# A change to a kernel

A Trainium2 kernel in raw Bass. Each change is traced through the code before it is run; then its result is given, and at the end why.

## The inputs

From the reference program:

~~~python
kernel_name = 'mk_adaln_d1_jaxref_r8_2581e8'
~~~

The reference program's inputs, by name, type and shape:

~~~text
L0_attn_x: float32 [16, 512, 128]
L0_attn_Wq: float32 [128, 128]
L0_attn_bq: float32 [128]
L0_attn_Wk: float32 [128, 128]
L0_attn_bk: float32 [128]
L0_attn_Wv: float32 [128, 128]
L0_attn_bv: float32 [128]
L0_attn_Wo: float32 [128, 128]
L0_attn_bo: float32 [128]
L0_attn_ln_g: float32 [128]
L0_attn_ln_b: float32 [128]
L0_ffn_router_w: float32 [128, 8]
L0_ffn_w_in: float32 [8, 128, 128]
L0_ffn_b_in: float32 [8, 128]
L0_ffn_w_out: float32 [8, 128, 128]
L0_ffn_b_out: float32 [8, 128]
L0_c: float32 [16, 128]
L0_wmod: float32 [128, 768]
~~~

## The kernel

This version passes the check below. Parts that the changes do not touch are left out, as marked.

~~~python
from contextlib import ExitStack
import concourse.bass as bass
from concourse import mybir
F32 = mybir.dt.float32
F32R = mybir.dt.float32r
ALU = mybir.AluOpType
ACT = mybir.ActivationFunctionType
AX = mybir.AxisListType
P = 128
LN_EPS = 1e-5
GATE_MIN = 0.25
HEAD_DIM = 8
DMA = 16
def adaln_block(nc, x, Wq, bq, Wk, bk, Wv, bv, Wo, bo, ln_g, ln_b, router_w, w_in, b_in, w_out, b_out, c, wmod, out, gate_scratch, route_scratch):
    NB, NTOK, C = x.shape
    T = NTOK // P
    NE = router_w.shape[1]
    HEADS = C // HEAD_DIM
    NMOD = wmod.shape[1] // C
# ... lines 20 to 22 left out
    assert C == P and NTOK == 512 and NE == 8 and w_in.shape[2] == P and NMOD == 6
# ... lines 24 to 26 left out
    with ExitStack() as ctx:
        def sb(name, shape, dt=F32):
            return ctx.enter_context(nc.sbuf_tensor(name, shape, dt))
        def sem(name):
            return ctx.enter_context(nc.semaphore(name))
        ident = sb("ident", [P, P])
        ones_col = sb("ones_col", [P, 1])
        neg_half = sb("neg_half", [P, T])
# ... lines 35 to 43 left out
        NROW = NE + 3
        rows = sb("rows", [NROW, P])
        cols = sb("cols", [P, NROW])
# ... lines 47 to 53 left out
        win_lo = sb("win_lo", [P, NE, P], F32R)
        wout = sb("wout", [P, NE, P])
        bout_ld = sb("bout_ld", [P, P])
        bout_hi = sb("bout_hi", [P, P], F32R)
        bout_part = sb("bout_part", [P, P])
        bout_rows = sb("bout_rows", [P, P])
        bout = sb("bout", [P, T, P], F32R)
        low_row = sb("low_row", [P, 1])
        high_row = sb("high_row", [P, 1])
        row_chunk = sb("row_chunk", [P, T])
        c_sb = sb("c_sb", [NB, P])
        silu_c = sb("silu_c", [NB, P])
        silu_cT = sb("silu_cT", [P, NB])
        wmod_sb = sb("wmod_sb", [P, NMOD, P])
        modT = sb("modT", [P, NB, 4])
        gsign_b = sb("gsign_b", [NB, P])
        gabs_b = sb("gabs_b", [NB, P])
        gb_rows = sb("gb_rows", [NB, P])
        gsign_a = sb("gsign_a", [NB, P])
        gabs_a = sb("gabs_a", [NB, P])
        ga_rows = sb("ga_rows", [NB, 2, P])
        lnb_bc = sb("lnb_bc", [P, NB])
        attn_const = sb("attn_const", [NB, P])
        gates = sb("gates", [P, NB, 2, P])
        gb_bc = sb("gb_bc", [P, NB, P])
# ... lines 79 to 93 stand in the diff
        kinv = sb("kinv", [P, 1])
        ek = sb("ek", [P, T, P])
        qmax = sb("qmax", [P, T * HEADS])
        qs = sb("qs", [P, T * HEADS, HEAD_DIM])
        eq = sb("eq", [P, T * HEADS, HEAD_DIM])
        qsum = sb("qsum", [P, T * HEADS])
        qinv = sb("qinv", [P, T * HEADS])
        qn = sb("qn", [P, T * HEADS, HEAD_DIM])
        qT = sb("qT", [P, NTOK])
        v_sb = sb("v_sb", [P, T, P])
        s2T = sb("s2T", [P, P])
        sw_rhs = sb("sw_rhs", [P, 2, P])
# ... lines 106 to 131 stand in the diff
        gateT_r = sb("gateT_r", [P, 2, P], F32R)
        gate_bc = sb("gate_bc", [P, 2, NE, NTOK])
        u = sb("u", [P, U, NTOK])
        v = sb("v", [P, U, NTOK])
        yg = sb("yg", [P, T, P])
        pH = ctx.enter_context(nc.psum_tensor("pH", [P, 2, NTOK], F32))
        pC = ctx.enter_context(nc.psum_tensor("pC", [P, NTOK], F32))
        pY = ctx.enter_context(nc.psum_tensor("pY", [P, NTOK], F32))
        pB = ctx.enter_context(nc.psum_tensor("pB", [P, NTOK], F32))
        pQV = ctx.enter_context(nc.psum_tensor("pQV", [P, T, 2, P], F32))
        pA = ctx.enter_context(nc.psum_tensor("pA", [P, NTOK], F32))
        pQV_flat = pQV[:, :, :, :].rearrange("p t w c -> p (t w c)")
        pQT = pQV_flat[:, 0:NTOK]
        pS = pC[:, 0:P]
        pGT = pB[:, P:2 * P]
        pSW = pC[:, P:3 * P]
        s = {n: sem(n) for n in (
# ... lines 149 to 160 stand in the diff
            if not (isinstance(value, int) and value <= 0):
                eng.wait_ge(s[name], value)
        def mine(e):
            return [i for i in range(NE) if (i in ON_POOL) == (e in ON_POOL)]
        def weighed(b, e):
            if e < 0:
                b, e = b - 1, e + NE
            return "vp_done" if e in ON_POOL else "v_done", len(mine(e)) * b + mine(e).index(e) + 1
        def gates_here(b, e):
            return f"part{e * PARTS // NE}_{b % 2}", DMA * (b // 2 + 1)
        def has(n):
            return 0 <= n < NB
        block = ctx.enter_context(nc.Block())
        @block.sync
        def _(sp):
            sp.dma_start(x_all[:, 0, :, :], x_v[0]).then_inc(s["x_loaded"], DMA)
            for j, wt in enumerate((Wq, Wv, Wk, Wo)):
                sp.dma_start(w_nat[:, j, :], wt).then_inc(s["w_loaded"], DMA)
            sp.dma_start(bq_bc[:, :], bq.rearrange("(a n) -> a n", a=1).to_broadcast([P, P])).then_inc(s["bias_loaded"], DMA)
            sp.dma_start(bo_bc[:, :], bo.rearrange("(a n) -> a n", a=1).to_broadcast([NB, P])).then_inc(s["bias_loaded"], DMA)
            sp.dma_start(bv_bc[:, :], bv.rearrange("(a n) -> a n", a=1).to_broadcast([P, P])).then_inc(s["bias_loaded"], DMA)
            def load_experts():
                sp.dma_start(rw[:, :], router_w).then_inc(s["experts_loaded"], DMA)
                sp.dma_start(win[:, :, :], w_in.rearrange("e d h -> d e h")).then_inc(s["experts_loaded"], DMA)
                sp.dma_start(wout[:, :, :], w_out.rearrange("e h d -> h e d")).then_inc(s["experts_loaded"], DMA)
                for row in range(0, P, NE):
                    sp.dma_start(bout_ld[row:row + NE, :], b_out).then_inc(s["bout_loaded"], DMA)
            def spread_mod_gates():
# ... lines 189 to 191 left out
                sp.dma_start(gates[:, :, :, :].rearrange("p b w c -> p (b w c)"),
                             gate_scratch.rearrange("(a b) n -> a (b n)", a=1).to_broadcast([P, NB * 2 * P])).then_inc(s["gates_loaded"], DMA)
            def spread_moe_gates():
# ... lines 195 to 197 left out
                sp.dma_start(gb_bc[:, :, :].rearrange("p b c -> p (b c)"),
                             gb_scratch.rearrange("(a b) n -> a (b n)", a=1).to_broadcast([P, NB * P])).then_inc(s["gb_loaded"], DMA)
# ... lines 200 to 205 left out
            def store_gates(n):
                sp.wait_ge(s["gateT_ready"], n + 1)
# ... lines 208 to 211 left out
            def spread_gates(n):
# ... lines 213 to 215 left out
                for j in range(PARTS):
                    es = slice(j * NE // PARTS, (j + 1) * NE // PARTS)
                    sp.dma_start(gate_bc[:, n % 2, es, :].rearrange("p e n -> p (e n)"),
                                 route_scratch[n % 2, es, :].rearrange("(a e) n -> a (e n)", a=1).to_broadcast([P, NE // PARTS * NTOK])
# ... lines 220 to 227 left out
                    spread_gates(b + 2)
            load_x(1)
            load_experts()
            load_x(2)
            spread_mod_gates()
            load_x(3)
            spread_moe_gates()
            for b in range(-5, NB):
                step(b)
            sp.wait_ge(s["stored"], DMA * NB)
        @block.gpsimd
        def _(pool):
            pool.memset(neg_half[:, :], -0.5)
            pool.memset(ones_col[:, :], 1.0)
            pool.memset(ident[:, :], 0.0).then_inc(s["const_set"], 1)
            pool.wait_ge(s["const_set"], 1)
            pool.affine_select(out=ident[:, :], in_=ident[:, :], compare_op=ALU.not_equal, fill=1.0, base=0,
                               pattern=[[-1, P]], channel_multiplier=1).then_inc(s["const_ready"], 1)
            def masks():
                pool.memset(blockmask[:, :], 1.0).then_inc(s["const_set"], 1)
                pool.wait_ge(s["const_set"], 2)
                bm = blockmask[:, :].rearrange("p (h d) -> p h d", d=HEAD_DIM)
                pool.affine_select(out=bm, in_=bm, compare_op=ALU.is_ge, fill=0.0, base=0,
                                   pattern=[[-HEAD_DIM, HEADS], [0, HEAD_DIM]], channel_multiplier=1).then_inc(s["const_set"], 1)
# ... lines 252 to 258 stand in the diff
            def expert_parts():
# ... lines 260 to 268 stand in the diff
                                   gates[:, n, 1, :].unsqueeze(1).to_broadcast([P, T, P]), ALU.add).then_inc(s["xg_ready"], 1)
            def gated_weight(n):
# ... lines 271 to 279 stand in the diff
                pool.tensor_tensor(h2_lo[:, n % 2, :], h2[:, :], h2_hi[:, n % 2, :].bitcast(F32), ALU.subtract).then_inc(s["h2lo_ready"], 1)
            def weigh(b, e):
                pool.wait_ge(s["gelu_done"], NE * b + e + 1)
                pool.wait_ge(s[gates_here(b, e)[0]], gates_here(b, e)[1])
                w(pool, "mm2_done", NE * b + e - U + 1)
                pool.tensor_tensor(v[:, e % U, :], u[:, e % U, :], gate_bc[:, b % 2, e, :], ALU.mult).then_inc(s["vp_done"], 1)
            def residual2(n):
                pool.wait_ge(s["yg_ready"], n + 1)
                pool.tensor_tensor(x_all[:, n, :, :], x_all[:, n, :, :], yg[:, :, :], ALU.add).then_inc(s["out_ready"], 1)
            def h_low(n):
                pool.wait_ge(s["hhi_ready"], n + 1)
                w(pool, "kT_done", n)
# ... lines 292 to 300 stand in the diff
                if has(b + 4):
                    rstd_L(b + 4)
                if has(b + 2):
                    rstd_B(b + 2)
                if has(b + 1):
                    weigh(b + 1, 1)
                if b == -3:
                    masks()
                    gates_loaded()
                if has(b + 3):
                    gated_const(b + 3)
                if has(b):
                    residual2(b)
                if has(b + 1):
                    weigh(b + 1, 3)
                if b == -2:
                    expert_parts()
                if has(b + 2):
                    h2_low(b + 2)
                if has(b + 1):
                    weigh(b + 1, 5)
                if has(b + 3):
                    gated_weight(b + 3)
                    rstd_O(b + 3)
# ... lines 325 to 327 left out
        def _(act):
# ... lines 329 to 336 left out
            act.activation(wqv_hi[:, :, :].rearrange("p a c -> p (a c)"), pQT[:, 0:2 * P], ACT.Copy).then_inc(s["w_hi_ready"], 1)
            act.activation(wk_hi[:, :], pQT[:, 2 * P:3 * P], ACT.Copy).then_inc(s["w_hi_ready"], 1)
            act.activation(woT[:, :], pQT[:, 3 * P:4 * P], ACT.Copy).then_inc(s["w_hi_ready"], 1)
# ... lines 340 to 344 left out
            def h_evac(n):
                act.wait_ge(s["hT_done"], n + 1)
                w(act, "hlo_ready", n)
                w(act, "kT_done", n)
                w(act, "qv_done", n)
                act.activation(h[:, :], pA[:, :], ACT.Identity, bias=modT[:, n, 1:2], scale=modT[:, n, 0:1])
                act.activation(h_hi[:, :], pA[:, :], ACT.Identity, bias=modT[:, n, 1:2], scale=modT[:, n, 0:1]).then_inc(s["hhi_ready"], 1)
            def h2_evac(n):
                act.wait_ge(s["h2T_done"], n + 1)
                w(act, "h2lo_ready", n)
                w(act, "logits_done", n)
                w(act, "mm1_done", NE * (n - 1))
                act.activation(h2[:, :], pB[:, :], ACT.Identity, bias=modT[:, n, 3:4], scale=modT[:, n, 2:3])
                act.activation(h2_hi[:, n % 2, :], pB[:, :], ACT.Identity, bias=modT[:, n, 3:4], scale=modT[:, n, 2:3]).then_inc(s["h2hi_ready"], 1)
            def ln1_apply(n):
                act.wait_ge(s["nmr1_ready"], n + 1)
                w(act, "hT_done", n)
                for t in range(T):
                    act.activation(xn1[:, t, :], x_all[:, n, t, :], ACT.Identity, bias=nmr1[:, t:t + 1], scale=rstd1[:, t:t + 1]).then_inc(s["xn1_ready"], 1)
            def ln2_apply(n):
                act.wait_ge(s["nmr2_ready"], n + 1)
                w(act, "h2T_done", n)
                for t in range(T):
                    act.activation(xn2[:, t, :], x_all[:, n, t, :], ACT.Identity, bias=nmr2[:, t:t + 1], scale=rstd2[:, t:t + 1]).then_inc(s["xn2_ready"], 1)
            def exp_k(n):
                act.wait_ge(s["kshift_ready"], n + 1)
                w(act, "ekT_done", n)
                w(act, "kinv_ready", n)
                act.activation(ekT[:, :], pA[:, :], ACT.Exp, bias=kshift[:, 0:1], accum_out=ksum[:, :]).then_inc(s["ek_exp"], 1)
            def exp_q(n):
                act.wait_ge(s["qs_ready"], n + 1)
                w(act, "qn_ready", n)
                act.activation(eq[:, :, :], qs[:, :, :], ACT.Exp).then_inc(s["eq_ready"], 1)
            def exp_router(n):
                act.wait_ge(s["lshift_ready"], n + 1)
                w(act, "gate2_ready", n)
                act.activation(elg[:, :, :], lshift[:, :, :], ACT.Exp).then_inc(s["elg_ready"], 1)
            def ek_evac(n):
                act.wait_ge(s["ekT_done"], n + 1)
                w(act, "state_done", n)
                act.activation(ek[:, :, :].rearrange("p t c -> p (t c)"), pA[:, :], ACT.Copy).then_inc(s["ek_ready"], 1)
            def qT_evac(n):
                act.wait_ge(s["qT_done"], n + 1)
                w(act, "cen_done", n)
                w(act, "proj_done", n)
                act.activation(qT[:, :], pQT, ACT.Copy).then_inc(s["qT_ready"], 1)
            def sw_evac(n):
                act.wait_ge(s["sw_done"], n + 1)
                act.wait_ge(s["kinv_ready"], n + 1)
                w(act, "cen_done", n)
                w(act, "proj_done", n)
                act.activation(sw[:, :, :].rearrange("p a c -> p (a c)"), pSW, ACT.Copy, scale=kinv[:, 0:1]).then_inc(s["sw_ready"], 1)
# ... lines 397 to 403 stand in the diff
                w(act, "gateTr_ready", n - 1)
                act.activation(gateT[:, n % 2, :], pGT, ACT.Copy).then_inc(s["gateT_ready"], 1)
            def gelu(b, e):
                act.wait_ge(s["mm1_done"], NE * b + e + 1)
                w(act, *weighed(b, e - U))
                act.activation(u[:, e % U, :], pH[:, e % 2, :], ACT.Gelu_apprx_tanh, bias=cols[:, e:e + 1]).then_inc(s["gelu_done"], 1)
            def step(b):
                if has(b + 1):
                    ln2_apply(b + 1)
                if has(b):
                    gelu(b, 5)
                if has(b + 2):
                    exp_k(b + 2)
                if b == -1:
                    expert_parts()
                if has(b + 1):
                    h2_evac(b + 1)
                if has(b + 2):
                    exp_q(b + 2)
                    ek_evac(b + 2)
                if has(b + 3):
                    ln1_apply(b + 3)
                if has(b + 1):
                    exp_router(b + 1)
# ... lines 428 to 451 left out
        def _(pe):
            mm = pe.matmul
            pe.wait_ge(s["const_ready"], 1)
# ... lines 455 to 457 left out
            for j in range(4):
                pe.transpose(pQT[:, j * P:(j + 1) * P], w_nat[:, j, :], ident[:, :]).then_inc(s["tr_w"], 1)
# ... lines 460 to 462 left out
            for i, j in enumerate((1, 0, 4, 3)):
                m = mm(pB[:, i * NB:(i + 1) * NB], wmod_sb[:, j, :], silu_cT[:, :], start=True, stop=True)
# ... lines 465 to 473 left out
            mm(pA[:, 0:P], cen[:, :], gain[:, :], start=True, stop=True).then_inc(s["mm_gain"], 1)
# ... lines 475 to 482 left out
            def hT(n):
                pe.wait_ge(s["xn1_ready"], T * (n + 1))
                w(pe, "ek_ready", n)
                for t in range(T):
                    i = pe.transpose(pA[:, t * P:(t + 1) * P], xn1[:, t, :], ident[:, :])
                i.then_inc(s["hT_done"], 1)
            def kT(n):
                pe.wait_ge(s["hlo_ready"], n + 1)
                mm(pA[:, :], wk_hi[:, :], h_hi[:, :], start=True, stop=False)
                mm(pA[:, :], wk_lo[:, :], h_hi[:, :], start=False, stop=False)
                mm(pA[:, :], wk_hi[:, :], h_lo[:, :], start=False, stop=True).then_inc(s["kT_done"], 1)
            def qv(n):
                pe.wait_ge(s["hlo_ready"], n + 1)
                w(pe, "sq_ready", n)
# ... lines 497 to 504 left out
                i.then_inc(s["qv_done"], 1)
            def ek_back(n):
                pe.wait_ge(s["ek_exp"], n + 1)
                for t in range(T):
                    i = pe.transpose(pA[:, t * P:(t + 1) * P], ekT[:, t * P:(t + 1) * P], ident[:, :])
                i.then_inc(s["ekT_done"], 1)
            def q_turn(n):
                pe.wait_ge(s["v_ready"], n + 1)
                pe.wait_ge(s["qn_ready"], n + 1)
                qf = qn[:, :, :].rearrange("p a d -> p (a d)")
                for t in range(T):
                    i = pe.transpose(pQT[:, t * P:(t + 1) * P], qf[:, t * P:(t + 1) * P], ident[:, :])
                i.then_inc(s["qT_done"], 1)
            def state(n):
                pe.wait_ge(s["v_ready"], n + 1)
                pe.wait_ge(s["ek_ready"], n + 1)
                w(pe, "x1_ready", T * n)
# ... lines 522 to 524 left out
            def state_weights(n):
                pe.wait_ge(s["s2T_ready"], n + 1)
                pe.wait_ge(s["wog_ready"], n + 1)
                mm(pSW, s2T[:, :], sw_rhs[:, :, :].rearrange("p a c -> p (a c)"), start=True, stop=True).then_inc(s["sw_done"], 1)
            def attend_centred(n):
                pe.wait_ge(s["sw_ready"], n + 1)
                pe.wait_ge(s["qT_ready"], n + 1)
                for t in range(T):
                    i = mm(pQT[:, t * P:(t + 1) * P], qT[:, t * P:(t + 1) * P], sw[:, 1, :], start=True, stop=True)
# ... lines 534 to 540 left out
            def h2T(n):
                pe.wait_ge(s["xn2_ready"], T * (n + 1))
                w(pe, "gateT_ready", n)
                for t in range(T):
                    i = pe.transpose(pB[:, t * P:(t + 1) * P], xn2[:, t, :], ident[:, :])
                i.then_inc(s["h2T_done"], 1)
            def logits(n):
                pe.wait_ge(s["h2hi_ready"], n + 1)
                for t in range(T):
                    i = mm(pB[:, t * NE:(t + 1) * NE], h2[:, t * P:(t + 1) * P], rw[:, :], start=True, stop=True)
                i.then_inc(s["logits_done"], 1)
            def gate_turn(n):
                pe.wait_ge(s["gate2_ready"], n + 1)
                pe.transpose(pGT, gate2[:, :, :, :].rearrange("p t k e -> p (t k e)"), ident[:, :]).then_inc(s["gateT_done"], 1)
            def hidden(b, e):
                pe.wait_ge(s["h2lo_ready"], b + 1)
# ... lines 557 to 561 left out
            def moe_bias(b):
                pe.wait_ge(s["gateTr_ready"], b + 1)
# ... lines 564 to 570 left out
            def step(b):
# ... lines 572 to 623 left out
                if has(b + 2):
                    logits(b + 2)
# ... lines 626 to 630 left out
        def _(dve):
            pmod = pB[:, 0:4 * NB].rearrange("p (i b) -> p i b", b=NB)
            def hold_gate(sign, mag, src, dst, done):
                dve.tensor_scalar(sign, src, 0.0, 2.0, ALU.is_ge, ALU.mult)
# ... lines 635 to 637 left out
                dve.scalar_tensor_tensor(out=mag, in0=mag, scalar=-1.0, in1=src, op0=ALU.mult, op1=ALU.max).then_inc(s["gate_steps"], 1)
# ... lines 639 to 643 left out
                dve.scalar_tensor_tensor(out=dst, in0=sign, scalar=-1.0, in1=mag, op0=ALU.add, op1=ALU.mult).then_inc(s[done], 1)
            hold_gate.count = 0
            def attention_parts():
# ... lines 647 to 649 left out
                dve.tensor_copy(cols[:, :], pC[:, 0:NROW]).then_inc(s["cols_ready"], 1)
                dve.wait_ge(s["cols_ready"], 1)
                dve.tensor_copy(lnb_bc[:, :], cols[:, NE + 2:NE + 3].to_broadcast([P, NB])).then_inc(s["cols_ready"], 1)
                dve.wait_ge(s["mm_mod"], 1)
                for i, plus in enumerate((1.0, 0.0, 1.0, 0.0)):
                    dve.tensor_scalar(modT[:, :, i], pmod[:, i, :], plus, None, ALU.add).then_inc(s["prep_mod"], 1)
                dve.wait_ge(s["w_hi_ready"], 3)
                dve.tensor_tensor(wqv_lo[:, :, :].rearrange("p a c -> p (a c)"), pQT[:, 0:2 * P],
                                  wqv_hi[:, :, :].rearrange("p a c -> p (a c)").bitcast(F32), ALU.subtract).then_inc(s["attn_w_ready"], 1)
                dve.tensor_tensor(wk_lo[:, :], pQT[:, 2 * P:3 * P], wk_hi[:, :].bitcast(F32), ALU.subtract).then_inc(s["attn_w_ready"], 1)
                dve.wait_ge(s["bias_loaded"], DMA * 3)
                dve.tensor_scalar(gain[:, :], woT[:, :], cols[:, NE + 1:NE + 2], None, ALU.mult).then_inc(s["gain_ready"], 1)
                dve.tensor_scalar(cen[:, :], ident[:, :], 1.0 / C, None, ALU.subtract).then_inc(s["cen_ready"], 1)
                dve.tensor_scalar(sw_rhs[:, 1, :], ident[:, :], 1.0 / C, None, ALU.subtract)
                dve.wait_ge(s["mm_gain"], 1)
                dve.tensor_copy(wo_gain[:, :], pA[:, 0:P]).then_inc(s["wo_gain_ready"], 1)
                dve.wait_ge(s["mm_ga"], 1)
                hold_gate(gsign_a[:, :], gabs_a[:, :], pY[0:NB, 0:P], ga_rows[:, 0, :], "ga_ready")
                dve.tensor_tensor(attn_const[:, :], pY[0:NB, P:2 * P], bo_bc[:, :], ALU.add).then_inc(s["ga_ready"], 1)
                dve.wait_ge(s["ga_ready"], 2)
                dve.tensor_tensor(ga_rows[:, 1, :], ga_rows[:, 0, :], attn_const[:, :], ALU.mult).then_inc(s["ga_ready"], 1)
                hold_gate(gsign_b[:, :], gabs_b[:, :], pY[0:NB, 2 * P:3 * P], gb_rows[:, :], "gb_ready")
            def state_parts():
                dve.wait_ge(s["const_ready"], 3)
                parity = ident[:, :].rearrange("p (a w e) -> p w a e", w=2, e=NE)
                dve.tensor_reduce(high_row[:, :], parity[:, 0, :, :], AX.XY, ALU.add)
                dve.tensor_reduce(low_row[:, :], parity[:, 1, :, :], AX.XY, ALU.add)
                dve.tensor_reduce(row_chunk[:, :], ident[:, :].rearrange("p (t k) -> p t k", t=T), AX.X, ALU.add)
            def expert_parts():
                dve.wait_ge(s["bout_loaded"], DMA * P // NE)
                dve.tensor_copy(bout_hi[:, :], bout_ld[:, :]).then_inc(s["bout_steps"], 1)
                dve.wait_ge(s["bout_steps"], 1)
                dve.tensor_tensor(bout_part[:, :], bout_ld[:, :], bout_hi[:, :].bitcast(F32), ALU.subtract).then_inc(s["bout_steps"], 1)
                dve.wait_ge(s["bout_steps"], 2)
                dve.tensor_scalar(bout_part[:, :], bout_part[:, :], low_row[:, 0:1], None, ALU.mult).then_inc(s["bout_steps"], 1)
                dve.wait_ge(s["bout_steps"], 3)
                dve.scalar_tensor_tensor(out=bout_rows[:, :], in0=bout_hi[:, :].bitcast(F32), scalar=high_row[:, 0:1],
                                         in1=bout_part[:, :], op0=ALU.mult, op1=ALU.add).then_inc(s["bout_steps"], 1)
                dve.wait_ge(s["bout_steps"], 4)
                for t in range(T):
                    i = dve.tensor_scalar(bout[:, t, :], bout_rows[:, :], row_chunk[:, t:t + 1], None, ALU.mult)
                i.then_inc(s["bout_ready"], 1)
            def ln1_stats(n):
                dve.wait_ge(s["x_loaded"], DMA * (n + 1))
                for t in range(T):
# ... lines 695 to 718 stand in the diff
                dve.tensor_tensor(qs[:, :, :].rearrange("p (t h) d -> p t (h d)", t=T), pQV[:, :, 0, :],
                                  bq_bc[:, :].unsqueeze(1).to_broadcast([P, T, P]), ALU.add).then_inc(s["qb_ready"], 1)
            def v_bias(n):
                dve.wait_ge(s["qv_done"], n + 1)
                w(dve, "state_done", n)
                dve.tensor_tensor(v_sb[:, :, :], pQV[:, :, 1, :], bv_bc[:, :].unsqueeze(1).to_broadcast([P, T, P]),
                                  ALU.add).then_inc(s["v_ready"], 1)
            def q_max(n):
                dve.wait_ge(s["qb_ready"], n + 1)
                dve.tensor_reduce(qmax[:, :], qs[:, :, :], AX.X, ALU.max).then_inc(s["qmax_done"], 1)
            def q_shift(n):
                dve.wait_ge(s["qmax_done"], n + 1)
                dve.tensor_tensor(qs[:, :, :], qs[:, :, :], qmax[:, :].unsqueeze(2).to_broadcast([P, T * HEADS, HEAD_DIM]),
                                  ALU.subtract).then_inc(s["qs_ready"], 1)
            def q_sum(n):
                dve.wait_ge(s["eq_ready"], n + 1)
                dve.tensor_reduce(qsum[:, :], eq[:, :, :], AX.X, ALU.add).then_inc(s["qsum_done"], 1)
            def q_inv(n):
                dve.wait_ge(s["qsum_done"], n + 1)
                dve.reciprocal(qinv[:, :], qsum[:, :]).then_inc(s["qinv_ready"], 1)
            def q_norm(n):
                dve.wait_ge(s["qinv_ready"], n + 1)
                w(dve, "qT_done", n)
                dve.tensor_tensor(qn[:, :, :], eq[:, :, :], qinv[:, :].unsqueeze(2).to_broadcast([P, T * HEADS, HEAD_DIM]),
                                   ALU.mult).then_inc(s["qn_ready"], 1)
            def k_inv(n):
                dve.wait_ge(s["ek_exp"], n + 1)
                w(dve, "sw_ready", n)
                dve.reciprocal(kinv[:, :], ksum[:, :]).then_inc(s["kinv_ready"], 1)
            def state_out(n):
                dve.wait_ge(s["state_done"], n + 1)
                w(dve, "sw_done", n)
# ... lines 751 to 760 stand in the diff
                dve.wait_ge(s["xg_ready"], n + 1)
                for t in range(T):
                    dve.scalar_tensor_tensor(out=x_all[:, n, t, :], in0=pC[:, t * P:(t + 1) * P], scalar=rstd_o[:, t:t + 1],
                                             in1=x_all[:, n, t, :], op0=ALU.mult, op1=ALU.add).then_inc(s["x1_ready"], 1)
            def ln2_stats(n):
                dve.wait_ge(s["x1_ready"], T * n + T)
                for t in range(T):
# ... lines 768 to 812 stand in the diff
                dve.wait_ge(s["gateT_ready"], n + 1)
                w(dve, "bias_done", n - 1)
                dve.tensor_copy(gateT_r[:, n % 2, :], gateT[:, n % 2, :]).then_inc(s["gateTr_ready"], 1)
            def weigh(b, e):
                dve.wait_ge(s["gelu_done"], NE * b + e + 1)
                dve.wait_ge(s[gates_here(b, e)[0]], gates_here(b, e)[1])
                w(dve, "mm2_done", NE * b + e - U + 1)
                dve.tensor_tensor(v[:, e % U, :], u[:, e % U, :], gate_bc[:, b % 2, e, :], ALU.mult).then_inc(s["v_done"], 1)
            def y_gated(b):
                dve.wait_ge(s["mm2_done"], NE * (b + 1))
                w(dve, "out_ready", b)
                dve.tensor_tensor(yg[:, :, :], pY[:, :].rearrange("p (t c) -> p t c", t=T),
                                  gb_bc[:, b, :].unsqueeze(1).to_broadcast([P, T, P]), ALU.mult).then_inc(s["yg_ready"], 1)
            def masks_here():
                dve.wait_ge(s["const_ready"], 3)
            def moe_gates_here():
                dve.wait_ge(s["gb_loaded"], DMA)
            def step(b):
                if has(b + 2):
                    q_inv(b + 2)
                if b == -2:
                    masks_here()
                if has(b + 2):
                    state_out(b + 2)
                    q_norm(b + 2)
                    k_inv(b + 2)
                if has(b + 1):
                    gates_out(b + 1)
                if b == -1:
                    state_parts()
                    expert_parts()
                if has(b + 1):
                    gates_turned(b + 1)
                if has(b):
                    weigh(b, 6)
                if has(b + 4):
                    ln1_stats(b + 4)
                if has(b + 2):
                    out_var(b + 2)
                if has(b):
                    weigh(b, 7)
                if has(b + 4):
                    ln1_var(b + 4)
                if has(b + 2):
                    residual1(b + 2)
                    ln2_stats(b + 2)
                    ln2_var(b + 2)
                if b == 0:
                    moe_gates_here()
                if has(b):
# ... lines 863 to 878 stand in the diff
                    q_shift(b + 3)
                if has(b + 1):
                    weigh(b + 1, 4)
                if has(b + 3):
                    v_bias(b + 3)
                    q_sum(b + 3)
                if has(b + 2):
                    route(b + 2)
            for b in range(-4, NB):
                step(b)
_INS = ["L0_attn_x", "L0_attn_Wq", "L0_attn_bq", "L0_attn_Wk", "L0_attn_bk", "L0_attn_Wv", "L0_attn_bv", "L0_attn_Wo",
        "L0_attn_bo", "L0_attn_ln_g", "L0_attn_ln_b", "L0_ffn_router_w", "L0_ffn_w_in", "L0_ffn_b_in", "L0_ffn_w_out",
        "L0_ffn_b_out", "L0_c", "L0_wmod"]
def kernel(**inputs):
    import numpy as np
    import concourse.bacc as bacc
    from concourse.bass_utils import run_bass_kernel_spmd
    nc = bacc.Bacc("TRN2", target_bir_lowering=False, num_devices=1)
    arrays, args = {}, []
    for name in _INS:
        a = np.ascontiguousarray(inputs[name])
        arrays[f"in_{name}"] = a
        args.append(nc.dram_tensor(f"in_{name}", a.shape, mybir.dt.from_np(a.dtype), kind="ExternalInput").ap())
    x_shape = arrays["in_L0_attn_x"].shape
# ... lines 903 to 908 left out
~~~

## The check

Each version is built for the chip and then run in the instruction-level simulator with its race detector on. The run must end, and the outputs must be finite and agree with the reference within bounds. A version can fail by a data race, a semaphore race, a deadlock, NaN or inf, wrong values, a read of memory that it has not written, or a refusal by the build. The simulator fills memory that was never written with NaN and refuses most reads of bytes that still belong to an earlier tile.

## Change 1, to the kernel above

~~~diff
--- before.py
+++ after.py
@@ -79,15 +79,13 @@
         x_all = sb("x_all", [P, NB, T, P])
         st1 = sb("st1", [P, T, 6])
         mv1 = sb("mv1", [P, T, 2])
-        ve1 = sb("ve1", [P, T])
         rstd1 = sb("rstd1", [P, T])
         nmr1 = sb("nmr1", [P, T])
         xn1 = sb("xn1", [P, T, P])
         h = sb("h", [P, NTOK])
         h_hi = sb("h_hi", [P, NTOK], F32R)
         h_lo = sb("h_lo", [P, NTOK], F32R)
-        kmax = sb("kmax", [P, 1])
-        kbmax = sb("kbmax", [P, 1])
+        nkmax = sb("nkmax", [P, 1])
         kshift = sb("kshift", [P, 1])
         ekT = sb("ekT", [P, NTOK])
         ksum = sb("ksum", [P, 1])
@@ -106,26 +104,22 @@
         sw = sb("sw", [P, 2, P])
         sq = sb("sq", [P, T, P])
         ssum = sb("ssum", [P, T])
-        ve_o = sb("ve_o", [P, T])
         rstd_o = sb("rstd_o", [P, T])
         st2 = sb("st2", [P, T, 6])
         mv2 = sb("mv2", [P, T, 2])
-        ve2 = sb("ve2", [P, T])
         rstd2 = sb("rstd2", [P, T])
         nmr2 = sb("nmr2", [P, T])
         xn2 = sb("xn2", [P, T, P])
         h2 = sb("h2", [P, NTOK])
         h2_hi = sb("h2_hi", [P, 2, NTOK], F32R)
         h2_lo = sb("h2_lo", [P, 2, NTOK], F32R)
-        lg = sb("lg", [P, T, NE])
-        top = sb("top", [P, T, 8])
-        top2 = sb("top2", [P, T, 8])
-        lg_cut = sb("lg_cut", [P, T, NE])
+        lmax = sb("lmax", [P, T])
+        top = sb("top", [P, 4, T, 8])
+        elg_cut = sb("elg_cut", [P, T, NE])
         lshift = sb("lshift", [P, T, NE])
         elg = sb("elg", [P, T, NE])
         esum = sb("esum", [P, T])
         einv = sb("einv", [P, T])
-        chosen = sb("chosen", [P, T, NE])
         echosen = sb("echosen", [P, T, NE])
         gate2 = sb("gate2", [P, T, 4, NE])
         gateT = sb("gateT", [P, 2, P])
@@ -149,12 +143,12 @@
             "x_loaded c_loaded w_loaded rows_loaded bias_loaded experts_loaded bout_loaded const_set const_ready silu_ready tr_silu tr_w tr_rows siluT_ready cols_ready "
             "w_hi_ready attn_w_ready gain_ready cen_ready mm_gain wo_gain_ready mm_mod mm_ga prep_mod gate_steps ga_ready gates_stored gates_loaded gb_ready gb_stored gb_loaded "
             "win_hi_ready bout_steps bout_ready expert_w_ready "
-            "st1_done mv1_done ve1_done rstd1_ready nmr1_ready xn1_ready "
-            "hT_done hhi_ready hlo_ready kT_done kmax_done kbmax_done kshift_ready ek_exp kinv_ready qv_done qb_ready qmax_done qs_ready v_ready "
+            "st1_done mv1_done rstd1_ready nmr1_ready xn1_ready "
+            "hT_done hhi_ready hlo_ready kT_done kmax_done kshift_ready ek_exp kinv_ready qv_done qb_ready qmax_done qs_ready v_ready "
             "eq_ready qsum_done qinv_ready qn_ready ekT_done ek_ready qT_done qT_ready state_done s2T_ready sw_done sw_ready cen_done proj_done "
-            "sq_ready ssum_done veo_done rstdo_ready xg_ready wog_ready x1_ready st2_done mv2_done ve2_done rstd2_ready nmr2_ready xn2_ready "
-            "h2T_done h2hi_ready h2lo_ready logits_done lg_ready top_done top2_done cut_done lshift_ready elg_ready "
-            "esum_done einv_done chosen_done gate_done ghi_done gate2_ready gateT_done gateT_ready gateTr_ready "
+            "sq_ready ssum_done rstdo_ready xg_ready wog_ready x1_ready st2_done mv2_done rstd2_ready nmr2_ready xn2_ready "
+            "h2T_done h2hi_ready h2lo_ready logits_done lmax_done top_done cut_done lshift_ready elg_ready "
+            "esum_done einv_done echosen_done gates_made gate2_ready gateT_done gateT_ready gateTr_ready "
             "row_stored mm1_done gelu_done v_done vp_done bias_done mm2_done yg_ready out_ready stored"
         ).split() + [f"part{j}_{half}" for j in range(PARTS) for half in range(2)]}
         def w(eng, name, value):
@@ -252,7 +246,7 @@
                 pool.wait_ge(s["const_set"], 3)
                 pool.affine_select(out=bm, in_=bm, compare_op=ALU.is_ge, fill=0.0, base=HEAD_DIM - 1,
                                    pattern=[[HEAD_DIM, HEADS], [0, HEAD_DIM]], channel_multiplier=-1).then_inc(s["const_ready"], 1)
-                pool.memset(top2[:, :, :], 3.0e38).then_inc(s["const_ready"], 1)
+                pool.memset(top[:, 1:4, :, :], 3.0e38).then_inc(s["const_ready"], 1)
             def gates_loaded():
                 pool.wait_ge(s["gates_loaded"], DMA)
                 pool.wait_ge(s["wo_gain_ready"], 1)
@@ -260,9 +254,12 @@
                 pool.wait_ge(s["win_hi_ready"], 1)
                 pool.tensor_tensor(win_lo[:, :, :], win[:, :, :], win_hi[:, :, :].bitcast(F32), ALU.subtract).then_inc(s["expert_w_ready"], 1)
             def rstd_L(n):
-                pool.wait_ge(s["ve1_done"], n + 1)
+                pool.wait_ge(s["mv1_done"], T * n + T)
                 w(pool, "xn1_ready", T * n)
-                pool.tensor_tensor(rstd1[:, :], ve1[:, :], neg_half[:, :], ALU.pow).then_inc(s["rstd1_ready"], 1)
+                pool.scalar_tensor_tensor(out=rstd1[:, :], in0=mv1[:, :, 1], scalar=LN_EPS, in1=neg_half[:, :], op0=ALU.add, op1=ALU.pow).then_inc(s["rstd1_ready"], 1)
+                pool.wait_ge(s["rstd1_ready"], n + 1)
+                pool.scalar_tensor_tensor(out=nmr1[:, :], in0=mv1[:, :, 0], scalar=-1.0, in1=rstd1[:, :],
+                                          op0=ALU.mult, op1=ALU.mult).then_inc(s["nmr1_ready"], 1)
             def gated_const(n):
                 w(pool, "xn1_ready", T * (n + 1))
                 pool.tensor_tensor(x_all[:, n, :, :], x_all[:, n, :, :],
@@ -271,9 +268,9 @@
                 w(pool, "sw_done", n)
                 pool.tensor_tensor(sw_rhs[:, 0, :], wo_gain[:, :], gates[:, n, 0, :], ALU.mult).then_inc(s["wog_ready"], 1)
             def rstd_O(n):
-                pool.wait_ge(s["veo_done"], n + 1)
+                pool.wait_ge(s["ssum_done"], n + 1)
                 w(pool, "x1_ready", T * n)
-                pool.tensor_tensor(rstd_o[:, :], ve_o[:, :], neg_half[:, :], ALU.pow).then_inc(s["rstdo_ready"], 1)
+                pool.scalar_tensor_tensor(out=rstd_o[:, :], in0=ssum[:, :], scalar=LN_EPS, in1=neg_half[:, :], op0=ALU.add, op1=ALU.pow).then_inc(s["rstdo_ready"], 1)
             def h2_low(n):
                 pool.wait_ge(s["h2hi_ready"], n + 1)
                 w(pool, "mm1_done", NE * (n - 1))
@@ -292,9 +289,12 @@
                 w(pool, "qv_done", n)
                 pool.tensor_tensor(h_lo[:, :], h[:, :], h_hi[:, :].bitcast(F32), ALU.subtract).then_inc(s["hlo_ready"], 1)
             def rstd_B(n):
-                pool.wait_ge(s["ve2_done"], n + 1)
+                pool.wait_ge(s["mv2_done"], T * n + T)
                 w(pool, "xn2_ready", T * n)
-                pool.tensor_tensor(rstd2[:, :], ve2[:, :], neg_half[:, :], ALU.pow).then_inc(s["rstd2_ready"], 1)
+                pool.scalar_tensor_tensor(out=rstd2[:, :], in0=mv2[:, :, 1], scalar=LN_EPS, in1=neg_half[:, :], op0=ALU.add, op1=ALU.pow).then_inc(s["rstd2_ready"], 1)
+                pool.wait_ge(s["rstd2_ready"], n + 1)
+                pool.scalar_tensor_tensor(out=nmr2[:, :], in0=mv2[:, :, 0], scalar=-1.0, in1=rstd2[:, :],
+                                          op0=ALU.mult, op1=ALU.mult).then_inc(s["nmr2_ready"], 1)
             def step(b):
                 if has(b + 3):
                     h_low(b + 3)
@@ -397,7 +397,7 @@
             def out_square(n):
                 act.wait_ge(s["cen_done"], n + 1)
                 w(act, "ssum_done", n)
-                act.activation(sq[:, :, :].rearrange("p t c -> p (t c)"), pQT, ACT.Square).then_inc(s["sq_ready"], 1)
+                act.activation(sq[:, :, :].rearrange("p t c -> p (t c)"), pQT, ACT.Square, scale=C ** -0.5).then_inc(s["sq_ready"], 1)
             def gateT_evac(n):
                 act.wait_ge(s["gateT_done"], n + 1)
                 w(act, "row_stored", T * DMA * (n - 1))
@@ -695,24 +695,15 @@
                     dve.bn_stats(st1[:, t, :], x_all[:, n, t, :]).then_inc(s["st1_done"], 1)
             def ln1_var(n):
                 dve.wait_ge(s["st1_done"], T * n + T)
+                w(dve, "nmr1_ready", n)
                 for t in range(T):
                     dve.bn_aggr(mv1[:, t, :], st1[:, t, :]).then_inc(s["mv1_done"], 1)
-                dve.wait_ge(s["mv1_done"], T * n + T)
-                w(dve, "rstd1_ready", n)
-                dve.tensor_scalar(ve1[:, :], mv1[:, :, 1], LN_EPS, None, ALU.add).then_inc(s["ve1_done"], 1)
-            def ln1_offset(n):
-                dve.wait_ge(s["rstd1_ready"], n + 1)
-                w(dve, "xn1_ready", T * n)
-                dve.scalar_tensor_tensor(out=nmr1[:, :], in0=mv1[:, :, 0], scalar=-1.0, in1=rstd1[:, :],
-                                         op0=ALU.mult, op1=ALU.mult).then_inc(s["nmr1_ready"], 1)
             def k_max(n):
                 dve.wait_ge(s["kT_done"], n + 1)
-                dve.tensor_reduce(kmax[:, :], pA[:, :], AX.X, ALU.max).then_inc(s["kmax_done"], 1)
+                dve.tensor_reduce(nkmax[:, :], pA[:, :], AX.X, ALU.max, negate=True).then_inc(s["kmax_done"], 1)
                 dve.wait_ge(s["kmax_done"], n + 1)
-                dve.tensor_tensor(kbmax[:, :], kmax[:, :], cols[:, NE:NE + 1], ALU.add).then_inc(s["kbmax_done"], 1)
-                dve.wait_ge(s["kbmax_done"], n + 1)
                 w(dve, "ek_exp", n)
-                dve.tensor_tensor(kshift[:, :], cols[:, NE:NE + 1], kbmax[:, :], ALU.subtract).then_inc(s["kshift_ready"], 1)
+                dve.tensor_scalar(kshift[:, :], nkmax[:, :], cols[:, NE:NE + 1], cols[:, NE:NE + 1], ALU.subtract, ALU.add).then_inc(s["kshift_ready"], 1)
             def q_bias(n):
                 dve.wait_ge(s["qv_done"], n + 1)
                 w(dve, "eq_ready", n)
@@ -751,10 +742,8 @@
                 dve.tensor_tensor(s2T[:, :], pS, blockmask[:, :], ALU.mult).then_inc(s["s2T_ready"], 1)
             def out_var(n):
                 dve.wait_ge(s["sq_ready"], n + 1)
+                w(dve, "rstdo_ready", n)
                 dve.tensor_reduce(ssum[:, :], sq[:, :, :], AX.X, ALU.add).then_inc(s["ssum_done"], 1)
-                dve.wait_ge(s["ssum_done"], n + 1)
-                w(dve, "rstdo_ready", n)
-                dve.tensor_scalar(ve_o[:, :], ssum[:, :], 1.0 / C, LN_EPS, ALU.mult, ALU.add).then_inc(s["veo_done"], 1)
             def residual1(n):
                 dve.wait_ge(s["proj_done"], n + 1)
                 dve.wait_ge(s["rstdo_ready"], n + 1)
@@ -768,45 +757,35 @@
                     dve.bn_stats(st2[:, t, :], x_all[:, n, t, :]).then_inc(s["st2_done"], 1)
             def ln2_var(n):
                 dve.wait_ge(s["st2_done"], T * n + T)
+                w(dve, "nmr2_ready", n)
                 for t in range(T):
                     dve.bn_aggr(mv2[:, t, :], st2[:, t, :]).then_inc(s["mv2_done"], 1)
-                dve.wait_ge(s["mv2_done"], T * n + T)
-                w(dve, "rstd2_ready", n)
-                dve.tensor_scalar(ve2[:, :], mv2[:, :, 1], LN_EPS, None, ALU.add).then_inc(s["ve2_done"], 1)
-            def ln2_offset(n):
-                dve.wait_ge(s["rstd2_ready"], n + 1)
-                w(dve, "xn2_ready", T * n)
-                dve.scalar_tensor_tensor(out=nmr2[:, :], in0=mv2[:, :, 0], scalar=-1.0, in1=rstd2[:, :],
-                                         op0=ALU.mult, op1=ALU.mult).then_inc(s["nmr2_ready"], 1)
             def route(n):
                 dve.wait_ge(s["logits_done"], n + 1)
-                dve.tensor_copy(lg[:, :, :].rearrange("p t e -> p (t e)"), pB[:, 0:T * NE]).then_inc(s["lg_ready"], 1)
-                for t in range(T):
-                    dve.max(top[:, t, :], pB[:, t * NE:(t + 1) * NE]).then_inc(s["top_done"], 1)
-                dve.wait_ge(s["top_done"], T * n + T)
-                dve.tensor_copy(top2[:, :, 0:2], top[:, :, 0:2]).then_inc(s["top2_done"], 1)
-                dve.wait_ge(s["lg_ready"], n + 1)
-                dve.wait_ge(s["top2_done"], n + 1)
-                dve.tensor_tensor(lshift[:, :, :], lg[:, :, :], top[:, :, 0:1].to_broadcast([P, T, NE]),
-                                  ALU.subtract).then_inc(s["lshift_ready"], 1)
-                for t in range(T):
-                    dve.match_replace(lg_cut[:, t, :], top2[:, t, :], lg[:, t, :], -3.0e38).then_inc(s["cut_done"], 1)
+                logits = pB[:, 0:T * NE].rearrange("p (t e) -> p t e", e=NE)
+                dve.tensor_reduce(lmax[:, :], logits, AX.X, ALU.max).then_inc(s["lmax_done"], 1)
+                dve.wait_ge(s["lmax_done"], n + 1)
+                w(dve, "elg_ready", n)
+                dve.tensor_tensor(lshift[:, :, :], logits, lmax[:, :].unsqueeze(2).to_broadcast([P, T, NE]), ALU.subtract).then_inc(s["lshift_ready"], 1)
             def gates_out(n):
-                dve.wait_ge(s["cut_done"], T * n + T)
-                dve.tensor_tensor(chosen[:, :, :], lg[:, :, :], lg_cut[:, :, :], ALU.not_equal).then_inc(s["chosen_done"], 1)
                 dve.wait_ge(s["elg_ready"], n + 1)
+                for t in range(T):
+                    dve.max(top[:, 0, t, :], elg[:, t, :]).then_inc(s["top_done"], 1)
                 dve.tensor_reduce(esum[:, :], elg[:, :, :], AX.X, ALU.add).then_inc(s["esum_done"], 1)
-                dve.wait_ge(s["chosen_done"], n + 1)
-                dve.tensor_tensor(echosen[:, :, :], elg[:, :, :], chosen[:, :, :], ALU.mult)
+                for t in range(T):
+                    dve.wait_ge(s["top_done"], T * n + t + 1)
+                    dve.match_replace(elg_cut[:, t, :], top[:, :, t, 0:2], elg[:, t, :], 0.0).then_inc(s["cut_done"], 1)
                 dve.wait_ge(s["esum_done"], n + 1)
                 dve.reciprocal(einv[:, :], esum[:, :]).then_inc(s["einv_done"], 1)
+                dve.wait_ge(s["cut_done"], T * n + T)
+                dve.tensor_tensor(echosen[:, :, :], elg[:, :, :], elg_cut[:, :, :], ALU.subtract).then_inc(s["echosen_done"], 1)
+                dve.wait_ge(s["echosen_done"], n + 1)
                 dve.wait_ge(s["einv_done"], n + 1)
                 w(dve, "gateT_done", n)
-                dve.tensor_tensor(gate2[:, :, 0, :], echosen[:, :, :], einv[:, :].unsqueeze(2).to_broadcast([P, T, NE]),
-                                  ALU.mult).then_inc(s["gate_done"], 1)
-                dve.wait_ge(s["gate_done"], n + 1)
-                dve.tensor_copy(gate2[:, :, 1, :].bitcast(F32R), gate2[:, :, 0, :]).then_inc(s["ghi_done"], 1)
-                dve.wait_ge(s["ghi_done"], n + 1)
+                spread = einv[:, :].unsqueeze(2).to_broadcast([P, T, NE])
+                dve.tensor_tensor(gate2[:, :, 0, :], echosen[:, :, :], spread, ALU.mult).then_inc(s["gates_made"], 1)
+                dve.tensor_tensor(gate2[:, :, 1, :].bitcast(F32R), echosen[:, :, :], spread, ALU.mult).then_inc(s["gates_made"], 1)
+                dve.wait_ge(s["gates_made"], 2 * (n + 1))
                 twice = lambda k: gate2[:, :, k, :].unsqueeze(2).to_broadcast([P, T, 2, NE])
                 dve.tensor_tensor(gate2[:, :, 2:4, :], twice(0), twice(1), ALU.subtract).then_inc(s["gate2_ready"], 1)
             def gates_turned(n):
@@ -863,16 +842,12 @@
                     y_gated(b)
                 if has(b + 1):
                     weigh(b + 1, 0)
-                if has(b + 2):
-                    ln2_offset(b + 2)
                 if has(b + 3):
                     k_max(b + 3)
                     q_bias(b + 3)
                     q_max(b + 3)
                 if has(b + 1):
                     weigh(b + 1, 2)
-                if has(b + 4):
-                    ln1_offset(b + 4)
                 if b == -4:
                     attention_parts()
                 if has(b + 3):
~~~

### Trace

1. Hunks in order.
- Allocations: `ve1`, `ve_o`, `ve2`, `kmax`, `kbmax`, `lg`, `top2`, `lg_cut`, `chosen` go. `nkmax`, `lmax`, `elg_cut` arrive, and `top` becomes `[P, 4, T, 8]`.
- Semaphores: the matching names go. `lmax_done`, `echosen_done`, `gates_made` arrive.
- `masks`: the 3.0e38 memset moves to `top[:, 1:4]`.
- `rstd_L`, `rstd_B`: Pool adds eps, takes the power, then writes `nmr1`/`nmr2`.
- `rstd_O`: reads `ssum`, eps folded in.
- `out_square`: `scale=C ** -0.5`.
- `ln1_var`, `ln2_var`: new wait on `nmr*_ready`, eps step removed, and the DVE offsets removed.
- `k_max`: negated reduce and one `tensor_scalar`.
- `out_var`: one reduce into `ssum`.
- `route`, `gates_out`: routing is done on `elg`.
- DVE `step`: the two offset calls go.
Space shrinks slightly overall (`top` at 512 bytes replaces two of 128, but `lg`, `chosen` and others go), so no sum is needed.

2. Layer norm arithmetic. `(mv1[:, :, 1] + LN_EPS) pow neg_half` is the former `ve1 pow -0.5`. `neg_half` is `[P, T]`, in0 is `[P, T]` with step 2, and all operands are SBUF. `nmr1 = (mean * -1) * rstd1` is the old formula. GpSimd already runs `pow` through `tensor_tensor`; the Trainium skill does not say whether the scalar-tensor-tensor form exists there, which is left as a small risk.

3. Is `rstd1` visible to the second Pool instruction? `pool.wait_ge(s["rstd1_ready"], n + 1)` stands between them, which also satisfies the skill's GPSIMD page on consecutive Pool instructions. For these two buffers ACT's `ln1_apply` waits only on `nmr1_ready`, and that increment follows the `rstd1_ready` wait, so both buffers are complete.

4. Can Pool overwrite `nmr1` while ACT reads it? For n=1, `w(pool, "xn1_ready", 4)` precedes both writes, and four increments mean all of `ln1_apply(0)` is done. For n=2 it is 8. The same holds for `xn2_ready` and `nmr2`. `mv1` is overwritten by `bn_aggr` after `w(dve, "nmr1_ready", n)`; the nmr instruction is the last reader and its predecessor was awaited. Covered.

5. The removed wait `mv1_done` on DVE also separated `bn_aggr(n)` reading `st1` from `bn_stats(n+1)` writing it. At b=-4 `ln1_var(0)` issues, then `attention_parts` runs, where DVE waits `cols_ready` 1 on its own later instruction. The PSUM page calls VectorE's queue strict FIFO. Step -3 then writes `st1`. For n=1 to 2, `k_max(0)`'s `kmax_done` wait lies between, and its `kT_done` wait too. From b=-2 on, `route(b+2)` waits `logits_done`, which descends from `nmr2_ready`, issued by Pool after its `mv1_done` wait of the same step. For `st2`, `route(n)` follows `ln2_var(n)` and its logits exist only after Pool waited `mv2_done` 4n+4. No open pair.

6. Does moving the offsets create a cycle? DVE `ln1_var(2)` at step -2 waits `nmr1_ready` 2, given by Pool `rstd_L(1)` at step -3, which needs `mv1_done` 8 from DVE step -3 and `xn1_ready` 4 from ACT `ln1_apply(0)`. That one needs `nmr1_ready` 1, from Pool step -4. Pool ends step -3 in `rstd_O(0)` waiting `ssum_done` 1, from DVE `out_var(0)` at step -2, which precedes `ln1_var(2)`. DVE's `masks_here` wait for `const_ready` 3 is fed in Pool step -3 before `rstd_O(0)`. `rstd_B(0)` at Pool step -2 needs `rstd_L(2)` first, fed by `ln1_var(2)`, which precedes `residual1(0)`. `ln2_var(1)` at step -1 needs `nmr2_ready` 1 from Pool step -2. At the last batch, `has` drops calls in pairs on both engines. The direction is always forward.

7. Output norm. `sq` becomes x²/128, so `ssum` is the variance and `rstd_o = (ssum + eps)^-0.5`. Could `ssum` be overwritten under Pool? `w(dve, "rstdo_ready", n)` precedes the reduce. Pool's `ssum_done >= n+1` and ACT's `ssum_done >= n` both see complete values.

8. `k_max`. Formerly b - (kmax + b); now (-kmax - b) + b, the same rounding order. `tensor_scalar(..., ALU.subtract, ALU.add)` takes two `[P, 1]` fp32 scalars, satisfying the rule that both share a dtype. `kmax_done` orders the `nkmax` read, `ek_exp` guards `kshift`, and `k_inv(n)` later waits `ek_exp` before the next `nkmax` write.

9. `route`. `logits` covers pB columns 0..31, one bank, with one PSUM input per DVE instruction. Could PE or ACT touch that bank while `lshift` reads it? `gate_turn(n)` waits `gate2_ready`, which descends from `elg_ready`, hence `lshift_ready`; `h2T(n+1)` waits `gateT_ready` n+1; `h2_evac(n)` finished before `logits(n)` could start. `lshift` overwrite waits `elg_ready` n. `lmax` was last read by `lshift(n-1)`, whose completion `gates_out(n-1)` awaited through `elg_ready`.

10. Selection. `elg` is monotone in the logits apart from table error. `max` fills `top[:, 0, t, :]`. `top[:, :, t, 0:2]` gives 4×2 = 8 values: the two largest and six of 3.0e38, which no exp output in (0, 1] equals. The replaced copy holds 0.0 at two places, so `elg - elg_cut` leaves exactly the two chosen. The match operand is a stepped pattern rather than eight adjacent values; it still has eight elements along the partition. The Trainium skill does not say such a pattern is refused.

11. Is the 3.0e38 region written before reading? Pool's memset is the third `const_ready` increment; `masks_here` waits 3 at b=-2, and `gates_out(0)` runs at b=-1. `max` writes plane 0 only. `top_done` 4n+t+1 is checked before match t: for n=0, 1 to 4; for n=1, 5 to 8. The increments come from one engine in order.

12. Gates. `cut_done` 4n+4, `esum_done`, `echosen_done` and `einv_done` are each awaited ahead of their reads. `gates_made` rises by two per batch and is awaited at 2(n+1), so both planes are present. Plane 1 is rounded through the F32R bitcast from the same product, and planes 2..3 are full minus rounded, as before. `gateT_done` n guards `gate2`. `elg` is rewritten only after `gate2_ready` n, after all its readers. `elg_cut`, `echosen`, `esum` and `einv` were last read before the awaited `gates_made`.

13. Weighing. The riskiest new accesses are Pool's `nmr1` write, closed by `w(pool, "xn1_ready", T * n)`, and the strided match operand, whose bytes are ordered by `const_ready` 3 and `top_done`. The left-out lines could name a removed semaphore, but nothing printed does. What remains is the builder's acceptance of the Pool form and of the 4×2 pattern. The forecast is a pass, with refusal by the build the main alternative.

Verdict before the run: it passes the check (chance of passing: 83 in 100).

### Result

The version was refused by the build.

~~~text
ValueError: I-404: Engine Pool is invalid for TensorScalarPtr instruction. Must be DVE. A scalar_tensor_tensor runs only on the Vector engine (DVE), and the compiler refuses the program. Use nc.vector.scalar_tensor_tensor
  line 232, in adaln_block: @block.gpsimd
  line 326, in _: step(b)
  line 302, in step: rstd_L(b + 4)
  line 259, in rstd_L: pool.scalar_tensor_tensor(out=rstd1[:, :], in0=mv1[:, :, 1], scalar=LN_EPS, in1=neg_half[:, :], op0=ALU.add, op1=ALU.pow).then_inc(s["rstd1_ready"], 1)
~~~

## Trying a fix

The build refuses `pool.scalar_tensor_tensor` at line 259, reached through `rstd_L(b + 4)` at line 302: a TensorScalarPtr instruction must be on DVE, and this one is on Pool. The change turned `rstd_L` from a Pool `tensor_tensor` into this form to fold in `LN_EPS`. The same slip stands at four other printed places: both `nmr` products and the powers in `rstd_O` and `rstd_B`. The repair has to keep the epsilon, power and offset work on Pool with an instruction Pool takes. Printed Pool code already uses `tensor_tensor` with add, mult and pow, so constant tiles of `LN_EPS` and -1.0 can stand in for the scalars. Each split needs a completion wait before its result is read again. Returning the work to DVE would undo the aim.

~~~diff
--- before.py
+++ after.py
@@ -33,4 +33,6 @@
         ones_col = sb("ones_col", [P, 1])
         neg_half = sb("neg_half", [P, T])
+        eps_tile = sb("eps_tile", [P, T])
+        neg_one = sb("neg_one", [P, T])
         blockmask = sb("blockmask", [P, P])
         w_nat = sb("w_nat", [P, 4, P])
@@ -144,8 +146,8 @@
             "w_hi_ready attn_w_ready gain_ready cen_ready mm_gain wo_gain_ready mm_mod mm_ga prep_mod gate_steps ga_ready gates_stored gates_loaded gb_ready gb_stored gb_loaded "
             "win_hi_ready bout_steps bout_ready expert_w_ready "
-            "st1_done mv1_done rstd1_ready nmr1_ready xn1_ready "
+            "st1_done mv1_done pre1_done rstd1_ready nmr1_ready xn1_ready "
             "hT_done hhi_ready hlo_ready kT_done kmax_done kshift_ready ek_exp kinv_ready qv_done qb_ready qmax_done qs_ready v_ready "
             "eq_ready qsum_done qinv_ready qn_ready ekT_done ek_ready qT_done qT_ready state_done s2T_ready sw_done sw_ready cen_done proj_done "
-            "sq_ready ssum_done rstdo_ready xg_ready wog_ready x1_ready st2_done mv2_done rstd2_ready nmr2_ready xn2_ready "
+            "sq_ready ssum_done preo_done rstdo_ready xg_ready wog_ready x1_ready st2_done mv2_done pre2_done rstd2_ready nmr2_ready xn2_ready "
             "h2T_done h2hi_ready h2lo_ready logits_done lmax_done top_done cut_done lshift_ready elg_ready "
             "esum_done einv_done echosen_done gates_made gate2_ready gateT_done gateT_ready gateTr_ready "
@@ -233,4 +235,6 @@
         def _(pool):
             pool.memset(neg_half[:, :], -0.5)
+            pool.memset(eps_tile[:, :], LN_EPS)
+            pool.memset(neg_one[:, :], -1.0)
             pool.memset(ones_col[:, :], 1.0)
             pool.memset(ident[:, :], 0.0).then_inc(s["const_set"], 1)
@@ -257,8 +261,10 @@
                 pool.wait_ge(s["mv1_done"], T * n + T)
                 w(pool, "xn1_ready", T * n)
-                pool.scalar_tensor_tensor(out=rstd1[:, :], in0=mv1[:, :, 1], scalar=LN_EPS, in1=neg_half[:, :], op0=ALU.add, op1=ALU.pow).then_inc(s["rstd1_ready"], 1)
+                pool.tensor_tensor(rstd1[:, :], mv1[:, :, 1], eps_tile[:, :], ALU.add).then_inc(s["pre1_done"], 1)
+                pool.tensor_tensor(nmr1[:, :], mv1[:, :, 0], neg_one[:, :], ALU.mult).then_inc(s["pre1_done"], 1)
+                pool.wait_ge(s["pre1_done"], 2 * (n + 1))
+                pool.tensor_tensor(rstd1[:, :], rstd1[:, :], neg_half[:, :], ALU.pow).then_inc(s["rstd1_ready"], 1)
                 pool.wait_ge(s["rstd1_ready"], n + 1)
-                pool.scalar_tensor_tensor(out=nmr1[:, :], in0=mv1[:, :, 0], scalar=-1.0, in1=rstd1[:, :],
-                                          op0=ALU.mult, op1=ALU.mult).then_inc(s["nmr1_ready"], 1)
+                pool.tensor_tensor(nmr1[:, :], nmr1[:, :], rstd1[:, :], ALU.mult).then_inc(s["nmr1_ready"], 1)
             def gated_const(n):
                 w(pool, "xn1_ready", T * (n + 1))
@@ -271,5 +277,7 @@
                 pool.wait_ge(s["ssum_done"], n + 1)
                 w(pool, "x1_ready", T * n)
-                pool.scalar_tensor_tensor(out=rstd_o[:, :], in0=ssum[:, :], scalar=LN_EPS, in1=neg_half[:, :], op0=ALU.add, op1=ALU.pow).then_inc(s["rstdo_ready"], 1)
+                pool.tensor_tensor(rstd_o[:, :], ssum[:, :], eps_tile[:, :], ALU.add).then_inc(s["preo_done"], 1)
+                pool.wait_ge(s["preo_done"], n + 1)
+                pool.tensor_tensor(rstd_o[:, :], rstd_o[:, :], neg_half[:, :], ALU.pow).then_inc(s["rstdo_ready"], 1)
             def h2_low(n):
                 pool.wait_ge(s["h2hi_ready"], n + 1)
@@ -292,8 +300,10 @@
                 pool.wait_ge(s["mv2_done"], T * n + T)
                 w(pool, "xn2_ready", T * n)
-                pool.scalar_tensor_tensor(out=rstd2[:, :], in0=mv2[:, :, 1], scalar=LN_EPS, in1=neg_half[:, :], op0=ALU.add, op1=ALU.pow).then_inc(s["rstd2_ready"], 1)
+                pool.tensor_tensor(rstd2[:, :], mv2[:, :, 1], eps_tile[:, :], ALU.add).then_inc(s["pre2_done"], 1)
+                pool.tensor_tensor(nmr2[:, :], mv2[:, :, 0], neg_one[:, :], ALU.mult).then_inc(s["pre2_done"], 1)
+                pool.wait_ge(s["pre2_done"], 2 * (n + 1))
+                pool.tensor_tensor(rstd2[:, :], rstd2[:, :], neg_half[:, :], ALU.pow).then_inc(s["rstd2_ready"], 1)
                 pool.wait_ge(s["rstd2_ready"], n + 1)
-                pool.scalar_tensor_tensor(out=nmr2[:, :], in0=mv2[:, :, 0], scalar=-1.0, in1=rstd2[:, :],
-                                          op0=ALU.mult, op1=ALU.mult).then_inc(s["nmr2_ready"], 1)
+                pool.tensor_tensor(nmr2[:, :], nmr2[:, :], rstd2[:, :], ALU.mult).then_inc(s["nmr2_ready"], 1)
             def step(b):
                 if has(b + 3):
~~~

All five Pool calls become `tensor_tensor`, which Pool already runs with these operations. The existing `xn1_ready`, `xn2_ready` and `x1_ready` waits cover the in-place tiles, and the new waits count only Pool's own earlier increments, so they add no cycle. The constants cost 32 bytes per partition, less than the change freed. The main risk is a second refusal that the first hid: the 4×2 match operand `top[:, :, t, 0:2]`, or `negate=True` on the reduce. Chance of passing: 77 in 100.

The patched version passed the check.

The run confirms that Pool accepts the ten `tensor_tensor` calls (four in `rstd_L`, four in `rstd_B`, two in `rstd_O`) which replace the five, and that the feared `top[:, :, t, 0:2]` and `negate=True` pass. No run tested each rewritten function alone, and the patched version was not run on a chip. The patch cures the fault for the check and keeps the work on Pool. It gives up the fused form for five more instructions and three more completion waits per batch, and for two constant tiles with their memsets. No other printed Pool call has the form.

## Why change 1 failed

The rule that decides the case comes from the build's message: the restriction lies on the instruction and engine as a pair, whatever the operands or ALU operations. Before the change, Pool did only the power, as a `tensor_tensor` on `ve1`, `ve2` and `ve_o`, while DVE added the epsilon and formed the offsets. The refusal comes at the call, so no semaphore or value of the failing version was tested.

On a chip. The build refuses this version, so no program exists and nothing reaches a chip.

The trace in hindsight. Step 2 failed in its weighing. It called the Pool form something "which is left as a small risk" and leaned on `pow` already running there through `tensor_tensor`. That shows the ALU operation is accepted in one instruction; it shows nothing about another instruction.

The printed code gave a hint. In the printed passing code every `scalar_tensor_tensor` is a `dve` call, while Pool's arithmetic is all `tensor_tensor`. The old kernel even split the work, with `LN_EPS` and the mean's factor on DVE and only the power on Pool. That split is no proof, but five new uses of an untried engine and instruction pair deserved more than a small risk.

Step 13 did name refusal of the Pool form as the main alternative, but weighed it too low. It paired it with the 4×2 pattern in `match_replace`; the patched version keeps that pattern and passes. The orders that steps 4 and 6 to 9 describe are kept in the patched version, where no race or deadlock was reported.

To carry over. When a change moves arithmetic to another engine, check the instruction and engine as a pair: `tensor_tensor` with `ALU.pow` on Pool does not make `scalar_tensor_tensor` legal there, which the build accepts only on DVE.
